# A change to a kernel

A Trainium2 kernel in raw Bass. Each change is traced through the code before it is run; then its result is given, and at the end why.

## The inputs

The reference program's inputs, by name, type and shape:

~~~text
L0_attn_x: float32 [8, 512, 128]
L0_attn_w_qkv: float32 [128, 384]
L0_attn_w_out: float32 [128, 128]
L0_attn_b_out: float32 [128]
L0_ffn_w_gate: float32 [352, 128]
L0_ffn_w_up: float32 [352, 128]
L0_ffn_w_down: float32 [128, 352]
L1_attn_Wq: float32 [128, 128]
L1_attn_bq: float32 [128]
L1_attn_Wk: float32 [128, 128]
L1_attn_bk: float32 [128]
L1_attn_Wv: float32 [128, 128]
L1_attn_bv: float32 [128]
L1_attn_Wo: float32 [128, 128]
L1_attn_bo: float32 [128]
L1_ffn_Wr1: float32 [128, 32]
L1_ffn_br1: float32 [32]
L1_ffn_Wr2: float32 [32, 8]
L1_ffn_br2: float32 [8]
L1_ffn_Ws1: float32 [128, 512]
L1_ffn_bs1: float32 [512]
L1_ffn_Ws2: float32 [512, 128]
L1_ffn_bs2: float32 [128]
L1_ffn_We1: float32 [8, 128, 512]
L1_ffn_be1: float32 [8, 512]
L1_ffn_We2: float32 [8, 512, 128]
L1_ffn_be2: float32 [8, 128]
~~~

## The kernel

This version passes the check below. Parts that the changes do not touch are left out, as marked.

~~~python
import concourse.bass as bass
from concourse import mybir
from concourse.alu_op_type import AluOpType as ALU
from contextlib import ExitStack
FP32 = mybir.dt.float32
BF16 = mybir.dt.bfloat16
I32 = mybir.dt.int32
U32 = mybir.dt.uint32
ACT = mybir.ActivationFunctionType
AX = mybir.AxisListType
P = 128
B, T = 8, 512
NT = T // P
NH, HD = 16, 8
NP = 3
HALF = 64
EARLY = 4
VW = HD + 1
HG = 4
F0 = 352
FC = [(0, 128), (128, 128), (256, 96)]
QB = 16
E, FE = 8, 512
EC = FE // P
EPS = 1e-5
SCALE = 1.0 / float(HD) ** 0.5
SLOTS = 16
NEX = 2
NMX = 3
TWO_ONES = 1.0 + 127 * 2.0 ** -16
TS = 256
CAP = B * T + TS
ROWS = E * CAP
XW = P + 2
PLANE = B * T + 1
FIRST_TILE = 0
FIRST_UNITS, FIRST_NEXT = 12, 6
FIRST_SHIFT = 3
NTILE = 2 * B * T // TS + E - 1
NFULL = -(-(2 * (B - 1) * T - E * (TS - 1)) // TS)
WROW = FE + EC * P + EC
NW = 4
LAST = B - 1
def head(g, j):
    return (g // 2 * HG + j) * 2 + g % 2
def main_rows(u):
    return slice(u * HALF, u * HALF + HALF)
def rest_rows(u):
    return slice(HALF - HD, HALF) if u else slice(HALF, HALF + HD)
def max_row(u, a):
    return HALF - HD - 2 + a if u else HALF + HD + a
def score_rows(u):
    return slice(0, P) if u else slice(0, HALF + HD + 2)
def phase(l, b):
    if l == 0:
        return max(0, 2 * b - 1)
    return 2 * b + 2 if b < LAST else 2 * B - 1
class Banks:
    def __init__(self, n):
        self.n = n
        self.place = {}
    def take(self, name):
        self.place[name] = len(self.place)
        return self.at(name)
    def at(self, name):
        i = self.place[name]
        return i % self.n, i // self.n
def two_layers(nc, x, w_qkv, w_out0, b_out0, w_gate, w_up, w_down, wqT, wkT, wvT, woT, bq, bk, bv, bo,
               wr1, br1, wr2, br2, w1s, b1s, w2s, wmoe, b2, scratch, rest, xsort, y2, base, out):
    ctx = ExitStack()
    with ctx:
        def sb(name, shape, dt=FP32):
            return ctx.enter_context(nc.sbuf_tensor(name, shape, dt))
        def sem(name):
            return ctx.enter_context(nc.semaphore(name))
# ... lines 76 to 117 left out
        x1 = sb("x1", [P, NT, P])
        macc = sb("macc", [P, 2, NT, P])
        hqT = sb("hqT", [P, 3, T])
        xq, att = sb("xq", [P, NT, P]), sb("att", [P, NT, P])
# ... lines 122 to 130 left out
        gsum, gpair, e2 = sb("gsum", [P, NT]), sb("gpair", [P, NT, 2]), sb("e2", [P, NT])
        tg = sb("tg", [P, B, 2, NT])
        oh = sb("oh", [P, B, 2, NT, E])
        mask = sb("mask", [P, NT + 1, E], BF16)
        wa, wb = sb("wa", [P, NT, E]), sb("wb", [P, NT, E])
        w9 = sb("w9", [P, NT, E + 1])
        w9T = sb("w9T", [E + 1, T])
        count = sb("count", [P, E])
        place, picked = sb("place", [P, NT, E]), sb("picked", [P, 2, NT, E])
        pos = sb("pos", [P, B, 2, NT])
        pos_i = sb("pos_i", [P, B, 2, NT], I32)
        tiles_i, tiles = sb("tiles_i", [P, E], I32), sb("tiles", [P, E])
        n_exp, ends, begins = sb("n_exp", [P, E]), sb("ends", [P, E]), sb("begins", [P, E])
        taken, skip = sb("taken", [P, E]), sb("skip", [P, E])
        one8 = sb("one8", [P, E])
        t_exp, t_row = sb("t_exp", [P, NTILE]), sb("t_row", [P, NTILE])
        w_row, x_row = sb("w_row", [P, NTILE], I32), sb("x_row", [P, NTILE], I32)
        end_row = sb("end_row", [P, E], I32)
        plane = [sb("plane0", [P, 2]), sb("plane1", [P, 2])]
        no_token = [sb("no_token0", [P, 2]), sb("no_token1", [P, 2])]
        aside = sb("aside", [P, NTILE, 2])
        y_row = sb("y_row", [P, NTILE, 2], I32)
        spare = [qs[0][:, :, :].rearrange("p h t -> p (h t)").bitcast(FP32), ks[0][:, :, :].rearrange("p h t -> p (h t)").bitcast(FP32)]
        wbuf = [spare[i // 2][:, i % 2 * WROW:(i % 2 + 1) * WROW] for i in range(NW)]
        xg = [spare[i][:, 2 * WROW:2 * WROW + 2 * XW].rearrange("p (h c) -> p h c", c=XW) for i in range(2)]
        xgT = [spare[i][:, 2 * WROW + 2 * XW:2 * WROW + 2 * XW + 2 * P] for i in range(2)]
        yo = [spare[i][:, 2 * WROW + 2 * XW + 2 * P:2 * WROW + 2 * XW + 4 * P] for i in range(2)]
        hm = [work[:, 0:EC * TS].rearrange("p (c t) -> p c t", c=EC),
              h_sb[:, :, :].rearrange("p t f -> p (t f)")[:, 0:EC * TS].rearrange("p (c t) -> p c t", c=EC)]
        over_tiles = [spare[i][:, 2 * WROW + 2 * XW + 4 * P:2 * WROW + 2 * XW + 4 * P + NTILE * E].rearrange("p (i e) -> p i e", e=E)
                      for i in range(2)]
        after, used = over_tiles
        zeros = spare[0][:, 4096 - 2 * XW:4096].rearrange("p (h c) -> p h c", c=XW)
        yb = [spare[i][:, 0:2 * T].rearrange("p (c t d) -> p c t d", c=2, t=NT) for i in range(2)]
        fb = [spare[i][:, 2 * T:3 * T].rearrange("p (t d) -> p t d", t=NT) for i in range(2)]
        ring_bank = ctx.enter_context(nc.psum_tensor("ring", [P, 512], FP32))
        acc = ctx.enter_context(nc.psum_tensor("sums", [P, 512], FP32))
        mx = [ctx.enter_context(nc.psum_tensor(f"mx{i}", [P, 2, 512], FP32)) for i in range(NMX)]
        ring, pairs, row_sets = Banks(1), Banks(NMX), Banks(1)
        ring_full, ring_free = sem("ring_full"), sem("ring_free")
        acc_free = sem("acc_free")
        mx_full = [sem(f"mx_full{i}") for i in range(NMX)]
        mx_free = [sem(f"mx_free{i}") for i in range(NMX)]
        weights_in, fp4_in, qkv0_in = sem("weights_in"), sem("fp4_in"), sem("qkv0_in")
        consts_set, vec_set = sem("consts_set"), sem("vec_set")
        fp4_done, ones_set = sem("fp4_done"), sem("ones_set")
        x_in = sem("x_in")
        var_ready = [sem("var_ready0"), sem("var_ready1")]
        rstd_ready = [sem("rstd_ready0"), sem("rstd_ready1")]
        xn_ready = [sem("xn_ready0"), sem("xn_ready1")]
        acc0_ready, macc_ready = sem("acc0_ready"), sem("macc_ready")
        qk_split, p3_ready = sem("qk_split"), sem("p3_ready")
        early_out, late_out = sem("early_out"), sem("late_out")
        max_in = [[sem(f"max_in{l}_{g}") for g in range(4)] for l in range(2)]
        stack_in = [[sem(f"stack_in{l}_{h}") for h in range(2)] for l in range(2)]
        rows_in = [[sem(f"rows_in{l}_{h}") for h in range(2)] for l in range(2)]
        pv_done = sem("pv_done")
        xq_ready, h_ready = sem("xq_ready"), sem("h_ready")
        rounded, fp4_scaled, first_ready = sem("rounded"), sem("fp4_scaled"), sem("first_ready")
        xq_scaled, h_scaled, high_ready = sem("xq_scaled"), sem("h_scaled"), sem("high_ready")
        lgd_ready, le_ready, gd_ready, e2_ready = sem("lgd_ready"), sem("le_ready"), sem("gd_ready"), sem("e2_ready")
        mask_ready, w9_ready, pos_ready = sem("mask_ready"), sem("w9_ready"), sem("pos_ready")
        scattered, zero_out, base_out = sem("scattered"), sem("zero_out"), sem("base_out")
        tiles_ready, y_row_ready, ends_ready = sem("tiles_ready"), sem("y_row_ready"), sem("ends_ready")
        w_in = [sem(f"w_in{i}") for i in range(NW)]
        xg_in = [sem(f"xg_in{i}") for i in range(2)]
        y_out = [sem("y_out0"), sem("y_out1")]
        yb_in, fb_in, result_out = [sem("yb_in0"), sem("yb_in1")], [sem("fb_in0"), sem("fb_in1")], sem("result_out")
        summed = sem("summed")
        N_WEIGHT_DMAS, N_FP4_DMAS = 18, 7
        N_EARLY, N_LATE = 16 * 4, 16 * 6
        N_MAX, N_STACK, N_ROWS = 16 * 2, 16 * 8, 16 * 4
        def wait(eng, s, value):
            if value > 0:
                eng.wait_ge(s, value)
        def ring_read(eng, name):
            eng.wait_ge(ring_free, ring.at(name)[1] + 1)
        def pair_read(eng, name):
            p, before = pairs.at(name)
            eng.wait_ge(mx_free[p], before + 1)
        def slot_of(l, b, k):
            return phase(l, b) * SLOTS + k
        def fp4_piece(n):
            start = n * 3 * P
            return work[:, start:min(start + 3 * P, 6 * P + F0)]
        def fp4_binade(n):
            return ex[:, 0, n, 0:fp4_piece(n).shape[1]]
        def units_a(b, k):
            if b == 1:
                first, last = FIRST_SHIFT, SLOTS - FIRST_SHIFT
                return [(1, 0, u) for u in ([k - first] if first <= k < last else [2 * k - SLOTS, 2 * k - SLOTS + 1] if k >= last else [])]
            if b >= 1:
                return [(1, b - 1, k)]
            if k < SLOTS - FIRST_UNITS:
                return [(0, 0, FIRST_UNITS + k)]
            return [(0, 1, k - FIRST_NEXT)] if k >= FIRST_NEXT else []
        def units_b(b, k):
            if b == 0:
                return [(0, 1, SLOTS - FIRST_NEXT + k)] if k < FIRST_NEXT else []
            return [(0, b + 1, k)] if b < LAST else []
        def rows_before(l, b):
            if l == 0:
                return (1, b - 1) if b >= 2 else (0, b)
            return (0, b + 2) if b < LAST else (1, LAST)
        block = ctx.enter_context(nc.Block())
        @block.tensor
        def _(pe):
            def to_ring(name):
                _, before = ring.take(name)
                wait(pe, ring_free, before)
                return ring_bank
            def transpose_tiles(name, src, cols=P):
                bank = to_ring(name)
                for t in range(NT):
                    done = pe.transpose(bank[0:cols, t * P:(t + 1) * P], src(t), ident[:, :])
                done.then_inc(ring_full, 1)
            def product(name, lhsT, rhs, rows=P, width=T):
                bank = to_ring(name)
                pe.matmul(bank[0:rows, 0:width], lhsT, rhs, start=True, stop=True).then_inc(ring_full, 1)
            def token_product(name, src, w, width=P):
                bank = to_ring(name)
                for t in range(NT):
                    done = pe.matmul(bank[:, t * width:(t + 1) * width], src[:, t * P:(t + 1) * P], w, start=True, stop=True)
                done.then_inc(ring_full, 1)
            def to_pair(name):
                p, before = pairs.take(name)
                wait(pe, mx_free[p], before)
                return mx[p], mx_full[p]
            def norm0(b):
                pe.wait_ge(xn_ready[0], b + 1)
                transpose_tiles(("xT0", b), lambda t: xn[0][:, t, :])
            def q0(b):
                ring_read(pe, ("xT0", b))
                product(("q0", b), wqkv_sb[:, 0:P], xnT[0][:, :])
            def k0(b):
                product(("k0", b), wqkv_sb[:, P:2 * P], xnT[0][:, :])
            def v0(b):
                token_product(("v0", b), xnT[0], wqkv_sb[:, 2 * P:3 * P])
            def quantized_x(b):
                pe.wait_ge(xq_ready, b + 1)
                transpose_tiles(("xqT", b), lambda t: xq[:, t, :])
# ... lines 272 to 281 left out
            def up_pair(b, i):
                bank, full = to_pair(("up", b, i))
                for j in range(2):
                    t = 2 * i + j
                    done = pe.matmul(bank[:, j, 0:F0], xqT[:, t * P:(t + 1) * P], wuT[:, :], start=True, stop=True)
                done.then_inc(full, 1)
            def ffn_hidden(b, c):
                if c == 0:
                    pe.wait_ge(h_ready, b * 2 + 2)
                    if b == 0:
                        ring_read(pe, "wd")
                f, n = FC[c]
                transpose_tiles(("hT", b, c), lambda t: h_sb[:, t, f:f + n], cols=n)
# ... lines 295 to 311 left out
            def max_rows(l, b, half):
                u = half * 8 + 7
                for i in range(2):
                    pair_read(pe, ("M", l, b, u, i))
                row_sets.take((l, b, half))
                transpose_tiles(("m", l, b, half), lambda t: nm[l][:, t, half * 8:half * 8 + 8], cols=NH // 2)
# ... lines 318 to 340 left out
            def flush_sums():
                while pending:
                    weighted_sums(*pending.pop())
# ... lines 344 to 350 left out
            def attention_transposed(l, b):
                ring_read(pe, ("oT", l, b, 2))
                transpose_tiles(("aT", l, b), lambda t: att[:, t, :])
            def attention_out(l, b):
                ring_read(pe, ("aT", l, b))
                token_product(("out", l, b), attT, wo_sb[l][:, :])
            def norm1(b):
                pe.wait_ge(xn_ready[1], b + 1)
                transpose_tiles(("xT1", b), lambda t: xn[1][:, t, 0:P])
            def q1(b):
                ring_read(pe, ("xT1", b))
                product(("q1", b), wq1_sb[:, :], xnT[1][:, :])
            def k1(b):
                product(("k1", b), wk1_sb[:, :], xnT[1][:, :])
            def v1(b):
                token_product(("v1", b), xnT[1], wv1_sb[:, :])
            def router_hidden(b):
                product(("r1", b), wr1_sb[:, :], xnT[1][:, :], rows=32)
            def router_logits(b):
                ring_read(pe, ("r1", b))
                token_product(("lg", b), r1_sb, wr2_sb[:, :], width=E)
            def shared_hidden(b, i):
                bank, full = to_pair(("H", b, i))
                for j in range(2):
                    c = 2 * i + j
                    done = pe.matmul(bank[:, j, :], w1_sb[:, c * P:(c + 1) * P], xnT[1][:, :], start=True, stop=True)
                done.then_inc(full, 1)
# ... lines 378 to 386 left out
            def gates_transposed(b):
                pe.wait_ge(w9_ready, b + 1)
                transpose_tiles(("wT", b), lambda t: w9[:, t, :], cols=E + 1)
# ... lines 390 to 398 left out
            def tile_in(i):
                pe.wait_ge(xg_in[i % 2], (i // 2 + 1) * 16)
                bank = to_ring(("T", i))
                for h in range(2):
                    done = pe.transpose(bank[:, h * P:(h + 1) * P], xg[i % 2][:, h, 0:P], ident[:, :])
                done.then_inc(ring_full, 1)
            def tile_hidden(i):
                pe.wait_ge(w_in[i % NW], (i // NW + 1) * 16)
                ring_read(pe, ("T", i))
                bank, full = to_pair(("TH", i))
                for c in range(EC):
                    done = pe.matmul(bank[:, c // 2, c % 2 * TS:(c % 2 + 1) * TS], wbuf[i % NW][:, c * P:(c + 1) * P], xgT[i % 2],
                                     start=True, stop=True)
                done.then_inc(full, 1)
            def tile_out(i):
                pair_read(pe, ("TH", i))
                bank, full = to_pair(("TO", i))
                for h in range(2):
                    for c in range(EC):
                        done = pe.matmul(bank[:, 0, h * P:(h + 1) * P], hm[i % 2][:, c, h * P:(h + 1) * P],
                                         wbuf[i % NW][:, FE + c * P:FE + (c + 1) * P], start=c == 0, stop=c == EC - 1)
                done.then_inc(full, 1)
            def work_a(b, k, place):
# ... lines 422 to 556 left out
            def gate_weights(name, n):
                pe.wait_ge(fp4_done, n + 1)
                bank = to_ring(name)
                for c, (f, m) in enumerate(FC):
                    done = pe.transpose(bank[:, f:f + m], work[0:m, (3 * n + c) * P:(3 * n + c + 1) * P], ident[0:m, 0:m])
                done.then_inc(ring_full, 1)
            def down_weights():
                pe.wait_ge(fp4_done, 3)
                bank = to_ring("wd")
                for c, (f, m) in enumerate(FC):
                    done = pe.transpose(bank[0:m, c * P:(c + 1) * P], work[:, 6 * P + f:6 * P + f + m], ident[:, :])
                done.then_inc(ring_full, 1)
# ... lines 569 to 619 left out
        def _(act):
            def from_ring(name):
                act.wait_ge(ring_full, ring.at(name)[1] + 1)
                return ring_bank
            def from_pair(name):
                p, before = pairs.at(name)
                act.wait_ge(mx_full[p], before + 1)
                return mx[p], mx_free[p]
            def copy_out(name, dst, rows=P, width=T):
                bank = from_ring(name)
                act.copy(dst, bank[0:rows, 0:width]).then_inc(ring_free, 1)
            def values0(b):
                bank = from_ring(("v0", b))
                wait(act, pv_done, slot_of(0, b - 1, SLOTS) if b else 0)
                act.copy(vs[0][:, :, :, VW:VW + HD].rearrange("p t h d -> p (t h) d"),
                         bank[:, :].rearrange("p (n d) -> p n d", d=HD)).then_inc(ring_free, 1)
            def qk_out(l, b, m):
                s = phase(l, b)
                wait(act, p3_ready, s)
                wait(act, early_out, s * N_EARLY)
                wait(act, late_out, s * N_LATE)
                bank = from_ring((f"q{l}" if m == 0 else f"k{l}", b))
                if l == 0:
# ... lines 643 to 647 left out
            def load_table(function, n):
                act.activation(table_out[:, n:n + 1], minus_half[:, 0:1], function)
# ... lines 650 to 664 left out
            def exponentials(l, b, k, i):
                s = slot_of(l, b, k)
                if i == 0:
                    wait(act, pv_done, s - NEX + 1)
                bank, free = from_pair(("E", l, b, k, i))
                act.activation(ex[:, s % NEX, 2 * i:2 * i + 2, :], bank[:, :, :], ACT.Exp, scale=SCALE).then_inc(free, 1)
            def sums_out(l, b, n):
                act.wait_ge(pv_done, slot_of(l, b, 8 * n + 8))
                act.copy(pv_sb[:, n, :], acc[:, :]).then_inc(acc_free, 1)
            def max_rows(l, b, half):
                layer, batches = rows_before(l, b)
                wait(act, rows_in[layer][half], batches * N_ROWS)
                bank = from_ring(("m", l, b, half))
                act.copy(nm_hl[:, half, 0, :], bank[0:NH // 2, :]).then_inc(high_ready, 1)
            def router_hidden(b):
                bank = from_ring(("r1", b))
                act.activation(r1_sb[:, :], bank[0:32, :], ACT.Relu, bias=br1_sb[:, 0:1]).then_inc(ring_free, 1)
            def router_exp(b):
                act.wait_ge(lgd_ready, b + 1)
                act.activation(le[:, :, :], le[:, :, :], ACT.Exp).then_inc(le_ready, 1)
            def router_tanh(b):
                act.wait_ge(gd_ready, b + 1)
                act.activation(e2[:, :], e2[:, :], ACT.Tanh, scale=0.25).then_inc(e2_ready, 1)
            def tile_hidden(i):
                bank, free = from_pair(("TH", i))
                for c in range(EC):
                    done = act.activation(hm[i % 2][:, c, :], bank[:, c // 2, c % 2 * TS:(c % 2 + 1) * TS], ACT.Silu,
                                          bias=wbuf[i % NW][:, FE + EC * P + c:FE + EC * P + c + 1])
                done.then_inc(free, 1)
            def work_a(b, k, place):
# ... lines 695 to 829 left out
        def _(dve):
            def from_ring(name):
                dve.wait_ge(ring_full, ring.at(name)[1] + 1)
                return ring_bank
            def from_pair(name):
                p, before = pairs.at(name)
                dve.wait_ge(mx_full[p], before + 1)
                return mx[p], mx_free[p]
            def norm_stats(l, b):
                src = x_sb if l == 0 else x1
                if l == 0:
                    dve.wait_ge(x_in, b * 16 + 16)
                wait(dve, xn_ready[l], b)
                dve.drain()
                for t in range(NT):
                    dve.bn_stats(stats[l][:, t, :], src[:, t, :])
            def norm_moments(l, b):
                dve.drain()
                for t in range(NT):
                    dve.bn_aggr(mv[l][:, t, :], stats[l][:, t, :])
                dve.drain()
                dve.tensor_scalar(veps[l][:, :], mv[l][:, :, 1], EPS, None, ALU.add).then_inc(var_ready[l], 1)
            def split_second(l, b):
                dve.wait_ge(first_ready, 2 * phase(l, b) + 2)
                ring_read(dve, (f"k{l}", b))
                dve.tensor_tensor(qk_f[:, :, :], qk_f[:, :, :], parts[:, 0, :, :], ALU.subtract)
            def split_third():
                dve.drain()
                dve.tensor_copy(parts[:, 1, :, :], qk_f[:, :, :]).then_inc(qk_split, 1)
            def values1(b):
                bank = from_ring(("v1", b))
                wait(dve, pv_done, slot_of(1, b - 1, SLOTS) if b else 0)
                dve.tensor_tensor(vs[1][:, :, :, VW:VW + HD], bank[:, :].rearrange("p (t h d) -> p t h d", t=NT, d=HD),
                                  bv_sb[:, :].rearrange("p (h d) -> p h d", d=HD).unsqueeze(1).broadcast_to([P, NT, NH, HD]),
                                  ALU.add).then_inc(ring_free, 1)
            def quantize_maxima(src, n):
                s3 = src.rearrange("p (k q) -> p k q", q=QB)
                dve.tensor_reduce(amax[:, 0:n // QB], s3, AX.X, ALU.max, apply_absolute_value=True)
            def quantize_scales(n, qsc):
# ... lines 869 to 875 left out
            def per_block(a, n):
                return a[:, 0:n // QB].unsqueeze(2).broadcast_to([P, n // QB, QB])
            def quantize_scaled(dst, src, n):
                s3, d3 = src.rearrange("p (k q) -> p k q", q=QB), dst.rearrange("p (k q) -> p k q", q=QB)
                dve.drain()
                dve.tensor_tensor(d3, s3, per_block(qrs, n), ALU.mult)
            def quantize_binades(dst, n, e2d):
                dve.drain()
                return dve.tensor_scalar(e2d.bitcast(I32), dst.bitcast(I32), 0x7F800000, None, ALU.bitwise_and)
            def quantize_x(b, step):
                src = xn[0][:, :, :].rearrange("p t c -> p (t c)")
                dst = xq[:, :, :].rearrange("p t c -> p (t c)")
                if step == 0:
                    dve.wait_ge(xn_ready[0], b + 1)
                    dve.drain()
                    quantize_maxima(src, T)
                if step == 1:
                    wait(dve, h_ready, 2 * b - 1)
                    quantize_scales(T, qsc[0])
                if step == 2:
                    wait(dve, ring_full, ring.at(("xqT", b - 1))[1] + 1 if b else 0)
                    quantize_scaled(dst, src, T)
                if step == 3:
                    wait(dve, h_ready, 2 * b)
                    quantize_binades(dst, T, binade[:, 0:T]).then_inc(xq_scaled, 1)
            def quantize_h(b, i, step):
                h = h_sb[:, 2 * i:2 * i + 2, :].rearrange("p t f -> p (t f)")
# ... lines 903 to 905 left out
                if step == 1:
                    wait(dve, xq_ready, b + 1)
                    quantize_scales(2 * F0, qsc[i])
                if step == 2:
                    quantize_scaled(h, h, 2 * F0)
                if step == 3:
                    wait(dve, h_ready, 2 * b + i)
                    quantize_binades(h, 2 * F0, binade[:, :]).then_inc(h_scaled, 1)
            def ffn_up(b, i):
                pair_read(dve, ("gate", b, i))
                bank, free = from_pair(("up", b, i))
                h = h_sb[:, 2 * i:2 * i + 2, :]
                dve.tensor_tensor(h, h, bank[:, :, 0:F0], ALU.mult).then_inc(free, 1)
            def ffn_down(b):
                bank = from_ring(("down", b))
                dve.wait_ge(acc0_ready, b + 1)
                a = acc0[:, b % 2, :, :].rearrange("p t c -> p (t c)")
                dve.tensor_tensor(a, a, bank[:, :], ALU.add).then_inc(ring_free, 1)
            def maxima(l, b, u, i):
                g, t = u // NT, u % NT
                bank, free = from_pair(("M", l, b, u, i))
                h = 4 * g + 2 * i
                dve.tensor_reduce(nm[l][:, t, h:h + 2], bank[:, :, :], AX.X, ALU.max, negate=True).then_inc(free, 1)
            def max_rows(l, b, half):
                bank = from_ring(("m", l, b, half))
                dve.wait_ge(high_ready, row_sets.at((l, b, half))[1] + 1)
                dve.tensor_tensor(nm_hl[:, half, 1, :], bank[0:NH // 2, :], nm_hl[:, half, 0, :], ALU.subtract).then_inc(ring_free, 1)
# ... lines 933 to 940 left out
            def add_projection(l, b):
                bank = from_ring(("out", l, b))
                if l == 0:
                    wait(dve, macc_ready, b)
                    wait(dve, xn_ready[1], b)
                    dst, res = x1[:, :, :], acc0[:, b % 2, :, :]
                else:
                    dst = res = macc[:, b % 2, :, :]
                dve.drain()
                dve.tensor_tensor(dst.rearrange("p t c -> p (t c)"), res.rearrange("p t c -> p (t c)"),
                                  bank[:, :], ALU.add).then_inc(ring_free, 1)
            def router_sort(b):
# ... lines 953 to 960 left out
            def router_choice(b):
                for t in range(NT):
                    dve.max_index(lidx[:, t, :], lsort[:, t, :], lg[:, t, :])
                dve.drain()
                dve.tensor_copy(lidxf[:, :, :], lidx[:, :, :])
            def router_hits(b):
# ... lines 967 to 971 left out
                dve.drain()
                wait(dve, ring_full, ring.at(("rank", b - 1))[1] + 1 if b else 0)
                dve.tensor_tensor(mask[:, 0:NT, :], oh[:, b, 0, :, :], oh[:, b, 1, :, :], ALU.add).then_inc(mask_ready, 1)
            def gate_difference(b):
# ... lines 976 to 983 left out
            def router_weights(b):
                dve.wait_ge(e2_ready, b + 1)
                dve.tensor_scalar(tg[:, b, 0, :], e2[:, :], 0.5, 0.5, ALU.mult, ALU.add)
                dve.tensor_scalar(tg[:, b, 1, :], e2[:, :], -0.5, 0.5, ALU.mult, ALU.add)
                dve.drain()
                for c, w in ((0, wa), (1, wb)):
                    dve.tensor_tensor(w[:, :, :], oh[:, b, c, :, :], tg[:, b, c, :].unsqueeze(2).broadcast_to([P, NT, E]), ALU.mult)
                dve.drain()
                wait(dve, ring_full, ring.at(("wT", b - 1))[1] + 1 if b else 0)
                dve.tensor_tensor(w9[:, :, 1:E + 1], wa[:, :, :], wb[:, :, :], ALU.add).then_inc(w9_ready, 1)
            def places(b):
# ... lines 995 to 1005 left out
            def shared_out(b):
                bank = from_ring(("o", b))
                dve.wait_ge(macc_ready, b + 1)
                m = macc[:, b % 2, :, :].rearrange("p t c -> p (t c)")
                dve.tensor_tensor(m, m, bank[:, :], ALU.add).then_inc(ring_free, 1)
            def tile_table(part):
# ... lines 1012 to 1016 left out
                def over(a):
                    return a[:, :].unsqueeze(1).broadcast_to([P, n, E])
# ... lines 1019 to 1064 left out
                    dve.tensor_scalar(row, row, taken[:, 0:1], None, ALU.add)
                    dve.drain()
                dve.tensor_scalar(row, row, float(TS), None, ALU.mult)
                dve.drain()
                dve.scalar_tensor_tensor(row, expert, float(CAP), row, ALU.mult, ALU.add)
                dve.drain()
                dve.tensor_scalar(x_row[:, columns], row, count[:, E - 1:E], None, ALU.min).then_inc(tiles_ready, 1)
            def tile_in(i):
                bank = from_ring(("T", i))
                dve.tensor_copy(xgT[i % 2], bank[:, 0:TS]).then_inc(ring_free, 1)
                dve.tensor_scalar(plane[i % 2][:, :], xg[i % 2][:, :, P + 1], t_exp[:, i:i + 1], float(PLANE), ALU.not_equal, ALU.mult)
                dve.scalar_tensor_tensor(no_token[i % 2][:, :], xg[i % 2][:, :, P], 0.0, aside[:, i, :], ALU.is_equal, ALU.mult)
                dve.drain()
                dve.tensor_tensor(plane[i % 2][:, :], plane[i % 2][:, :], xg[i % 2][:, :, P], ALU.add)
                dve.drain()
                dve.tensor_tensor(y_row[:, i, :], plane[i % 2][:, :], no_token[i % 2][:, :], ALU.add).then_inc(y_row_ready, 1)
            def tile_out(i):
                bank, free = from_pair(("TO", i))
                wait(dve, y_out[i % 2], i // 2 * 32)
                dve.tensor_copy(yo[i % 2], bank[:, 0, 0:TS]).then_inc(free, 1)
            def tile_step(i):
                if i == 0:
                    tile_in(0)
                if i + 1 < NTILE:
                    tile_in(i + 1)
                if i >= 1:
                    tile_out(i - 1)
            def combine(b):
                if b < LAST:
                    dve.wait_ge(fb_in[b % 2], 16 * (b // 2 + 1))
                    dst = fb[b % 2]
                else:
                    dve.drain()
                    dst = macc[:, LAST % 2, :, :]
                dve.wait_ge(yb_in[b % 2], 32 * (b // 2 + 1))
                for c in range(2):
                    for t in range(NT):
                        done = dve.scalar_tensor_tensor(dst[:, t, :], yb[b % 2][:, c, t, :], tg[:, b, c, t:t + 1], dst[:, t, :],
                                                        ALU.mult, ALU.add)
                    if c == 0:
                        dve.drain()
                done.then_inc(summed, 1)
            def work_a(b, k, place):
                at = (k, place)
                if b <= LAST:
                    if at == ((0, "d") if b else (SLOTS - FIRST_UNITS, "a")):
                        max_rows(0, b, 1)
                    if at == (1, "m"):
                        quantize_h(b, 1, 0)
                    if at == (2, "m"):
                        quantize_h(b, 1, 1)
                    if at == (2, "c"):
                        quantize_h(b, 1, 2)
                    if at == (5, "m"):
                        quantize_h(b, 1, 3)
                    if at == (14, "a"):
                        ffn_down(b)
                if 1 <= b < LAST:
                    if at == (3 if b > 1 else 6, "c"):
                        split_second(0, b + 1)
                    if at == (4 if b > 1 else 7, "m"):
                        split_third()
                if b + 1 <= LAST:
                    if at == (12, "m"):
                        quantize_x(b + 1, 0)
                    if at == (13, "m"):
                        quantize_x(b + 1, 1)
# ... lines 1132 to 1303 left out
        def _(pool):
            def normalize(l, b):
                src = x_sb if l == 0 else x1
                pool.wait_ge(var_ready[l], b + 1)
                pool.tensor_tensor(rstd[l][:, :], veps[l][:, :], minus_half[:, :], ALU.pow).then_inc(rstd_ready[l], 1)
# ... lines 1309 to 1317 left out
                for t in range(NT):
                    done = pool.tensor_scalar(xn[l][:, t, 0:P], src[:, t, :], mv[l][:, t, 0:1], rstd[l][:, t:t + 1], ALU.subtract, ALU.mult)
                done.then_inc(xn_ready[l], 1)
            def residual0(b):
                if b >= 2:
                    ring_read(pool, ("out", 0, b - 2))
                pool.tensor_tensor(acc0[:, b % 2, :, :], x_sb[:, :, :], bo_sb[0][:, :].unsqueeze(1).broadcast_to([P, NT, P]),
                                   ALU.add).then_inc(acc0_ready, 1)
            def residual1(b):
                if b >= 2:
                    pool.wait_ge(base_out, 16 * (b - 1))
                pool.tensor_tensor(macc[:, b % 2, :, :], x1[:, :, :], bo_sb[1][:, :].unsqueeze(1).broadcast_to([P, NT, P]),
                                   ALU.add).then_inc(macc_ready, 1)
            def third_part(l, b):
                pool.wait_ge(qk_split, phase(l, b) + 1)
                for m in range(2):
                    done = pool.tensor_tensor(parts[:, 2, m, :], qk_f[:, m, :], parts[:, 1, m, :], ALU.subtract)
                done.then_inc(p3_ready, 1)
            def per_block(a, n):
                return a[:, 0:n // QB].unsqueeze(2).broadcast_to([P, n // QB, QB])
# ... lines 1338 to 1345 left out
            def round_x(b):
                pool.wait_ge(xq_scaled, b + 1)
                round_and_scale(xq[:, :, :].rearrange("p t c -> p (t c)"), T, binade[:, 0:T], qsc[0], xq_ready, 3 * b + 3 if b else 1)
            def round_h(b, i):
                pool.wait_ge(h_scaled, 2 * b + i + 1)
                round_and_scale(h_sb[:, 2 * i:2 * i + 2, :].rearrange("p t f -> p (t f)"), 2 * F0, binade[:, :], qsc[i], h_ready, 3 * b + 4 + i)
            def round_weights(n):
                pool.wait_ge(fp4_scaled, n + 1)
                w = fp4_piece(n)
                round_and_scale(w, w.shape[1], fp4_binade(n), qsc[1 + n], fp4_done, n + 1 if n else 0)
            def scatter(b):
                pool.wait_ge(pos_ready, b + 1)
                for c in range(2):
                    for t in range(NT):
                        pool.indirect_dma_start(out=xsort[:, :], out_offset=bass.IndirectOffsetOnAxis(ap=pos_i[:, b, c, t:t + 1], axis=0),
                                                in_=xn[1][:, t, :], in_offset=None).then_inc(scattered, 16)
            def scatter_results(i):
                pool.wait_ge(y_row_ready, i + 1)
                pair_read(pool, ("TO", i))
                for h in range(2):
                    pool.indirect_dma_start(out=y2[:, :], out_offset=bass.IndirectOffsetOnAxis(ap=y_row[:, i, h:h + 1], axis=0),
                                            in_=yo[i % 2][:, h * P:(h + 1) * P], in_offset=None).then_inc(y_out[i % 2], 16)
            def set_ones(l):
                for n, (rows, first, value) in enumerate([(qs[l][0:HALF], 1, 0.0), (ks[l][0:32], 1, 0.0),
                                                          (ks[l][32:HALF], 1, TWO_ONES), (ks[l][HALF:HALF + 32], 0, TWO_ONES)]):
                    pool.memset(rows[:, first:NH:2, :].bitcast(FP32), value).then_inc(ones_set, 1)
                    pool.wait_ge(ones_set, l * 4 + n + 1)
            pool.memset(work[:, :], 0.0).then_inc(consts_set, 1)
# ... lines 1374 to 1376 left out
            pool.affine_select(out=ident[:, :], in_=ident[:, :], compare_op=ALU.not_equal, fill=1.0,
                               base=0, pattern=[[-1, P]], channel_multiplier=1).then_inc(consts_set, 1)
            pool.affine_select(out=upper_f[:, :], in_=upper_f[:, :], compare_op=ALU.is_gt, fill=0.0,
                               base=0, pattern=[[1, P]], channel_multiplier=-1)
            pool.iota(iota8[:, :], pattern=[[1, E]], base=0, channel_multiplier=0, allow_small_or_imprecise_dtypes=True)
            pool.iota(ebase[:, :], pattern=[[CAP, E]], base=0, channel_multiplier=0, allow_small_or_imprecise_dtypes=True)
            pool.iota(iota_t[:, :], pattern=[[1, NTILE]], base=0, channel_multiplier=0, allow_small_or_imprecise_dtypes=True)
            pool.iota(aside[:, :, :], pattern=[[2 * TS, NTILE], [2 * P, 2]], base=2 * PLANE, channel_multiplier=2,
                      allow_small_or_imprecise_dtypes=True)
            pool.iota(token[:, :], pattern=[[P, NT]], base=0, channel_multiplier=1,
                      allow_small_or_imprecise_dtypes=True).then_inc(consts_set, 1)
            pool.memset(minus_half[:, :], -0.5).then_inc(consts_set, 1)
# ... lines 1389 to 1396 left out
            normalize(0, 1)
            residual0(1)
            round_weights(1)
            round_weights(2)
            third_part(0, 1)
            pool.wait_ge(p3_ready, 2)
            set_ones(1)
            round_h(0, 0)
            for b in range(B):
                if 1 < b < LAST:
                    third_part(0, b + 1)
                round_h(b, 1)
                if b == 1:
                    third_part(0, 2)
                if b >= 1:
                    scatter(b - 1)
                if b + 1 <= LAST:
                    round_x(b + 1)
                normalize(1, b)
                residual1(b)
                if b + 2 <= LAST:
                    normalize(0, b + 2)
                    residual0(b + 2)
                if b + 1 <= LAST:
                    round_h(b + 1, 0)
                third_part(1, b)
            scatter(LAST)
            for i in range(NTILE):
                scatter_results(i)
            pool.wait_ge(result_out, 16 * B)
        @block.sync
        def _(sp):
            def load_x(b):
                if b >= 1:
                    sp.wait_ge(acc0_ready, b)
                    sp.wait_ge(xn_ready[0], b)
                sp.dma_start(x_sb[:, :, :], x[b].rearrange("(t p) c -> p t c", p=P)).then_inc(x_in, 16)
            def by_row(l, b, m):
                return scratch[b % 2, l, m].rearrange("h (d n) t -> (h d) n t", n=8)
            def store_early(l, b):
                sp.wait_ge(qk_split, phase(l, b) + 1)
                q, k = by_row(l, b, 0), by_row(l, b, 1)
                for i in range(2):
                    sp.dma_start(q[:, 2 * i:2 * i + 2, :], parts[:, i:i + 1, 0, :].broadcast_to([P, 2, T])).then_inc(early_out, 16)
                    sp.dma_start(k[:, 2 * i:2 * i + 2, :], parts[:, 0:2, 1, :]).then_inc(early_out, 16)
            def store_late(l, b):
                sp.wait_ge(p3_ready, phase(l, b) + 1)
                q, k = by_row(l, b, 0), by_row(l, b, 1)
                sp.dma_start(q[:, 4:6, :], parts[:, 0:2, 0, :]).then_inc(late_out, 16)
                sp.dma_start(q[:, 6:8, :], parts[:, 2:3, 0, :].broadcast_to([P, 2, T])).then_inc(late_out, 16)
                sp.dma_start(k[:, 4:6, :], parts[:, 2:3, 1, :].broadcast_to([P, 2, T])).then_inc(late_out, 16)
                sp.dma_start(k[:, 6:8, :], parts[:, 0:2, 1, :]).then_inc(late_out, 16)
                for m in range(2):
                    sp.dma_start(rest[b % 2, l, m].rearrange("h d t -> (h d) t"), parts[:, NP - 1, m, :]).then_inc(late_out, 16)
            def load_max(l, b, groups=range(4)):
                sp.wait_ge(early_out, (phase(l, b) + 1) * N_EARLY)
                for g in groups:
                    if b >= 1:
                        p, before = pairs.at(("M", l, b - 1, g * NT + NT - 1, 1))
                        sp.wait_ge(mx_full[p], before + 1)
                    for m, dst in ((0, qm[l]), (1, km[l])):
                        src = scratch[b % 2, l, m, 4 * g:4 * g + 4].rearrange("h (d n) t -> (h d) n t", n=8)
                        sp.dma_start(dst[:, g, :], src[:, 0:EARLY, :]).then_inc(max_in[l][g], 16)
            def load_stacks(l, b, half):
                if half == 0:
                    sp.wait_ge(late_out, (phase(l, b) + 1) * N_LATE)
                if b >= 1:
                    sp.wait_ge(pv_done, slot_of(l, b - 1, 8 * half + 8))
                for m, dst in ((1, ks[l]), (0, qs[l])):
                    for u in range(2):
                        heads = slice(half * 8 + u, half * 8 + 8, 2)
                        sp.dma_start(dst[main_rows(u), heads, :], scratch[b % 2, l, m, heads].rearrange("h r t -> r h t")).then_inc(stack_in[l][half], 16)
                        sp.dma_start(dst[rest_rows(u), heads, :], rest[b % 2, l, m, heads].rearrange("h d t -> d h t")).then_inc(stack_in[l][half], 16)
            def load_rows(l, b, half):
                ring_read(sp, ("m", l, b, half))
                for a in range(2):
                    for u in range(2):
                        r = max_row(u, a)
                        sp.dma_start(qs[l][r:r + 1, half * 8 + u:half * 8 + 8:2, :], nm_hl[u:NH // 2:2, half, a, :]).then_inc(rows_in[l][half], 16)
            def clear_behind(e):
                end = sp.value_load(end_row[0:1, e:e + 1], min_val=0, max_val=ROWS - TS)
                sp.dma_start(xsort[bass.ds(end, TS), :].rearrange("(h p) c -> p h c", p=P), zeros).then_inc(zero_out, 16)
            def fetch_weights(i):
                first = sp.value_load(w_row[0:1, i:i + 1], min_val=0, max_val=(E - 1) * P)
                if i >= NW:
                    p, before = pairs.at(("TO", i - NW))
                    sp.wait_ge(mx_full[p], before + 1)
                sp.dma_start(wbuf[i % NW], wmoe[bass.ds(first, P), :]).then_inc(w_in[i % NW], 16)
            def fetch_tokens(i):
                first = sp.value_load(x_row[0:1, i:i + 1], min_val=0, max_val=ROWS - TS)
                if i >= 2:
                    sp.wait_ge(ring_full, ring.at(("T", i - 2))[1] + 1)
                    sp.wait_ge(y_row_ready, i - 1)
                sp.dma_start(xg[i % 2], xsort[bass.ds(first, TS), :].rearrange("(h p) c -> p h c", p=P)).then_inc(xg_in[i % 2], 16)
            def store_base(b):
                ring_read(sp, ("out", 1, b))
                sp.dma_start(base[b].rearrange("(t p) c -> p t c", p=P), macc[:, b % 2, :, :]).then_inc(base_out, 16)
            def store_result(b):
                if b < LAST:
                    sp.wait_ge(summed, b + 1)
                else:
                    ring_read(sp, ("out", 1, b))
                src = fb[b % 2] if b < LAST else macc[:, LAST % 2, :, :]
                sp.dma_start(out[b].rearrange("(t p) c -> p t c", p=P), src).then_inc(result_out, 16)
            load_x(0)
            sp.dma_start(wqkv_sb[:, :], w_qkv).then_inc(qkv0_in, 16)
            for dst, src in [(wo_sb[0][:, :], w_out0), (wo_sb[1][:, :], woT),
                             (bo_sb[0][:, :], b_out0.partition_broadcast(P)), (bo_sb[1][:, :], bo.partition_broadcast(P)),
                             (wq1_sb[:, :], wqT), (wk1_sb[:, :], wkT), (wv1_sb[:, :], wvT),
                             (bqk_sb[:, 0:1], bq.rearrange("(p a) -> p a", a=1)),
                             (bqk_sb[:, 1:2], bk.rearrange("(p a) -> p a", a=1)),
                             (bv_sb[:, :], bv.partition_broadcast(P)),
                             (wr1_sb[:, :], wr1), (br1_sb[:, :], br1.rearrange("(p a) -> p a", a=1)),
                             (wr2_sb[:, :], wr2), (br2_sb[:, :], br2.partition_broadcast(P)),
                             (w1_sb[:, :], w1s), (b1_sb[:, :], b1s), (w2_sb[:, :, :], w2s), (b2_sb[:, :], b2)]:
                sp.dma_start(dst, src).then_inc(weights_in, 16)
            load_x(1)
            store_early(0, 0)
            load_max(0, 0)
            store_late(0, 0)
            sp.wait_ge(ones_set, 4)
            load_stacks(0, 0, 0)
            load_stacks(0, 0, 1)
            load_x(2)
            store_early(0, 1)
            load_max(0, 1, [0])
            load_rows(0, 0, 0)
            load_max(0, 1, [1])
            store_late(0, 1)
            load_max(0, 1, [2, 3])
            load_rows(0, 0, 1)
            for b in range(B + 1):
                if 1 <= b <= LAST:
# ... lines 1530 to 1559 left out
                    fetch_weights(1)
                    fetch_tokens(1)
                store_early(1, b)
                load_max(1, b)
                store_late(1, b)
                if b == 0:
                    sp.wait_ge(ones_set, 8)
                load_stacks(1, b, 0)
            for i in range(2, NTILE):
                if i == 4:
                    sp.wait_ge(ends_ready, 1)
                    for e in range(E):
                        clear_behind(e)
                if i == 8:
                    load_stacks(1, LAST, 1)
                if i == 12:
                    store_base(LAST - 1)
                    load_rows(1, LAST, 0)
                if i == NFULL - 1:
                    sp.wait_ge(tiles_ready, 2)
                if i == NFULL:
                    load_rows(1, LAST, 1)
                    sp.wait_ge(zero_out, 16 * E)
                    sp.wait_ge(scattered, 16 * 8 * B)
                fetch_weights(i)
                fetch_tokens(i)
            sp.wait_ge(y_out[0], 32 * ((NTILE + 1) // 2))
            sp.wait_ge(y_out[1], 32 * (NTILE // 2))
            for b in range(B):
                if b >= 2:
                    sp.wait_ge(summed, b - 1)
                for c in range(2):
                    first = c * PLANE + 1 + b * T
                    sp.dma_start(yb[b % 2][:, c, :, :], y2[first:first + T, :].rearrange("(t p) c -> p t c", p=P)).then_inc(yb_in[b % 2], 16)
                if b < LAST:
                    if b >= 2:
                        sp.wait_ge(result_out, 16 * (b - 1))
                    sp.wait_ge(base_out, 16 * (b + 1))
                    sp.dma_start(fb[b % 2], base[b].rearrange("(t p) c -> p t c", p=P)).then_inc(fb_in[b % 2], 16)
                if b >= 1:
                    store_result(b - 1)
            store_result(LAST)
def kernel(**inputs):
    import numpy as np
    import concourse.bacc as bacc
    from concourse.bass_utils import run_bass_kernel_spmd
    def a(name):
        return np.asarray(inputs[name])
    w1 = a("L1_ffn_We1")
    w2 = a("L1_ffn_We2").reshape(E, EC, P, P).transpose(0, 2, 1, 3).reshape(E, P, EC * P)
    b1 = a("L1_ffn_be1").reshape(E, EC, P).transpose(0, 2, 1)
    arrays = {
        "x": a("L0_attn_x"),
        "w_qkv": a("L0_attn_w_qkv"), "w_out0": a("L0_attn_w_out"), "b_out0": a("L0_attn_b_out"),
        "w_gate": a("L0_ffn_w_gate"), "w_up": a("L0_ffn_w_up"), "w_down": a("L0_ffn_w_down"),
        "wqT": a("L1_attn_Wq").T, "wkT": a("L1_attn_Wk").T, "wvT": a("L1_attn_Wv").T, "woT": a("L1_attn_Wo").T,
        "bq": a("L1_attn_bq"), "bk": a("L1_attn_bk"), "bv": a("L1_attn_bv"), "bo": a("L1_attn_bo"),
        "wr1": a("L1_ffn_Wr1"), "br1": a("L1_ffn_br1"), "wr2": a("L1_ffn_Wr2"), "br2": a("L1_ffn_br2"),
        "w1s": a("L1_ffn_Ws1"), "b1s": a("L1_ffn_bs1").reshape(EC, P).T,
        "w2s": a("L1_ffn_Ws2").reshape(EC, P, P).transpose(1, 0, 2),
        "wmoe": np.concatenate([w1, w2, b1], axis=2).reshape(E * P, WROW),
        "b2": np.concatenate([a("L1_ffn_bs2")[None], a("L1_ffn_be2")]),
    }
    arrays = {name: np.ascontiguousarray(v) for name, v in arrays.items()}
    nc = bacc.Bacc("TRN2", target_bir_lowering=False, num_devices=1)
    args = {name: nc.dram_tensor(name, v.shape, FP32, kind="ExternalInput").ap() for name, v in arrays.items()}
    scratch = nc.dram_tensor("scratch", (2, 2, 2, NH, HALF, T), BF16, kind="Internal").ap()
    rest = nc.dram_tensor("rest", (2, 2, 2, NH, HD, T), BF16, kind="Internal").ap()
    xsort = nc.dram_tensor("xsort", (ROWS, XW), FP32, kind="Internal").ap()
    y2 = nc.dram_tensor("y2", (3 * PLANE + 2 * NTILE * TS, P), FP32, kind="Internal").ap()
    base = nc.dram_tensor("base", (B, T, P), FP32, kind="Internal").ap()
    out = nc.dram_tensor("out", (B, T, P), FP32, kind="ExternalOutput").ap()
    two_layers(nc, **args, scratch=scratch, rest=rest, xsort=xsort, y2=y2, base=base, out=out)
    r = run_bass_kernel_spmd(nc, [arrays], core_ids=[0])
    return r.results[0]["out"]
~~~

## The check

Each version is built for the chip and then run in the instruction-level simulator with its race detector on. The run must end, and the outputs must be finite and agree with the reference within bounds. A version can fail by a data race, a semaphore race, a deadlock, NaN or inf, wrong values, a read of memory that it has not written, or a refusal by the build. The simulator fills memory that was never written with NaN and refuses most reads of bytes that still belong to an earlier tile. The race detector takes semaphore waits and drains, with what follows from them, as order. Queue order serves between TensorE's matmuls and transposes, except in the row-tile case below; on another engine it does not order a compute instruction's write after an earlier compute instruction's read, whatever the distance. It also counts as data races, when nothing orders them, two engines on one PSUM bank and 32-partition quadrant, reads included; two matmuls from different row tiles of one tiling mode into one bank and quadrant; and two Pool instructions in which different Q7 cores both read or both write the same 16 partitions, the cores being counted from each operand's start partition. A wait on an engine's compute instruction covers its earlier compute instructions. Most reads of SBUF or PSUM bytes last written under another tensor's name are refused, padding included.

## Change 1, to the kernel above

~~~diff
--- before.py
+++ after.py
@@ -39,7 +39,7 @@
 NTILE = 2 * B * T // TS + E - 1
 NFULL = -(-(2 * (B - 1) * T - E * (TS - 1)) // TS)
 WROW = FE + EC * P + EC
-NW = 4
+NW, NRES = 4, 4
 LAST = B - 1
 def head(g, j):
     return (g // 2 * HG + j) * 2 + g % 2
@@ -161,8 +161,9 @@
                       for i in range(2)]
         after, used = over_tiles
         zeros = spare[0][:, 4096 - 2 * XW:4096].rearrange("p (h c) -> p h c", c=XW)
-        yb = [spare[i][:, 0:2 * T].rearrange("p (c t d) -> p c t d", c=2, t=NT) for i in range(2)]
-        fb = [spare[i][:, 2 * T:3 * T].rearrange("p (t d) -> p t d", t=NT) for i in range(2)]
+        result = [spare[i % 2][:, i // 2 * 3 * T:(i // 2 + 1) * 3 * T] for i in range(NRES)]
+        yb = [result[i][:, 0:2 * T].rearrange("p (c t d) -> p c t d", c=2, t=NT) for i in range(NRES)]
+        fb = [result[i][:, 2 * T:3 * T].rearrange("p (t d) -> p t d", t=NT) for i in range(NRES)]
         ring_bank = ctx.enter_context(nc.psum_tensor("ring", [P, 512], FP32))
         acc = ctx.enter_context(nc.psum_tensor("sums", [P, 512], FP32))
         mx = [ctx.enter_context(nc.psum_tensor(f"mx{i}", [P, 2, 512], FP32)) for i in range(NMX)]
@@ -195,7 +196,8 @@
         w_in = [sem(f"w_in{i}") for i in range(NW)]
         xg_in = [sem(f"xg_in{i}") for i in range(2)]
         y_out = [sem("y_out0"), sem("y_out1")]
-        yb_in, fb_in, result_out = [sem("yb_in0"), sem("yb_in1")], [sem("fb_in0"), sem("fb_in1")], sem("result_out")
+        yb_in, fb_in = [sem(f"yb_in{i}") for i in range(NRES)], [sem(f"fb_in{i}") for i in range(NRES)]
+        result_out = [sem(f"result_out{i}") for i in range(NRES)]
         summed = sem("summed")
         N_WEIGHT_DMAS, N_FP4_DMAS = 18, 7
         N_EARLY, N_LATE = 16 * 4, 16 * 6
@@ -1091,15 +1093,15 @@
                     tile_out(i - 1)
             def combine(b):
                 if b < LAST:
-                    dve.wait_ge(fb_in[b % 2], 16 * (b // 2 + 1))
-                    dst = fb[b % 2]
+                    dve.wait_ge(fb_in[b % NRES], 16 * (b // NRES + 1))
+                    dst = fb[b % NRES]
                 else:
                     dve.drain()
                     dst = macc[:, LAST % 2, :, :]
-                dve.wait_ge(yb_in[b % 2], 32 * (b // 2 + 1))
+                dve.wait_ge(yb_in[b % NRES], 32 * (b // NRES + 1))
                 for c in range(2):
                     for t in range(NT):
-                        done = dve.scalar_tensor_tensor(dst[:, t, :], yb[b % 2][:, c, t, :], tg[:, b, c, t:t + 1], dst[:, t, :],
+                        done = dve.scalar_tensor_tensor(dst[:, t, :], yb[b % NRES][:, c, t, :], tg[:, b, c, t:t + 1], dst[:, t, :],
                                                         ALU.mult, ALU.add)
                     if c == 0:
                         dve.drain()
@@ -1423,7 +1425,8 @@
             scatter(LAST)
             for i in range(NTILE):
                 scatter_results(i)
-            pool.wait_ge(result_out, 16 * B)
+            for i in range(NRES):
+                pool.wait_ge(result_out[i], 16 * (B // NRES))
         @block.sync
         def _(sp):
             def load_x(b):
@@ -1491,13 +1494,22 @@
             def store_base(b):
                 ring_read(sp, ("out", 1, b))
                 sp.dma_start(base[b].rearrange("(t p) c -> p t c", p=P), macc[:, b % 2, :, :]).then_inc(base_out, 16)
+            def load_results(b):
+                wait(sp, summed, b - NRES + 1)
+                for c in range(2):
+                    first = c * PLANE + 1 + b * T
+                    sp.dma_start(yb[b % NRES][:, c, :, :], y2[first:first + T, :].rearrange("(t p) c -> p t c", p=P)).then_inc(yb_in[b % NRES], 16)
+            def load_base(b):
+                wait(sp, result_out[b % NRES], 16 * (b // NRES))
+                sp.wait_ge(base_out, 16 * (b + 1))
+                sp.dma_start(fb[b % NRES], base[b].rearrange("(t p) c -> p t c", p=P)).then_inc(fb_in[b % NRES], 16)
             def store_result(b):
                 if b < LAST:
                     sp.wait_ge(summed, b + 1)
                 else:
                     ring_read(sp, ("out", 1, b))
-                src = fb[b % 2] if b < LAST else macc[:, LAST % 2, :, :]
-                sp.dma_start(out[b].rearrange("(t p) c -> p t c", p=P), src).then_inc(result_out, 16)
+                src = fb[b % NRES] if b < LAST else macc[:, LAST % 2, :, :]
+                sp.dma_start(out[b].rearrange("(t p) c -> p t c", p=P), src).then_inc(result_out[b % NRES], 16)
             load_x(0)
             sp.dma_start(wqkv_sb[:, :], w_qkv).then_inc(qkv0_in, 16)
             for dst, src in [(wo_sb[0][:, :], w_out0), (wo_sb[1][:, :], woT),
@@ -1586,18 +1598,16 @@
             sp.wait_ge(y_out[0], 32 * ((NTILE + 1) // 2))
             sp.wait_ge(y_out[1], 32 * (NTILE // 2))
             for b in range(B):
-                if b >= 2:
-                    sp.wait_ge(summed, b - 1)
-                for c in range(2):
-                    first = c * PLANE + 1 + b * T
-                    sp.dma_start(yb[b % 2][:, c, :, :], y2[first:first + T, :].rearrange("(t p) c -> p t c", p=P)).then_inc(yb_in[b % 2], 16)
+                if b >= NRES:
+                    store_result(b - NRES)
+                load_results(b)
+                if b < NRES:
+                    load_base(b)
+            for b in range(NRES, B):
                 if b < LAST:
-                    if b >= 2:
-                        sp.wait_ge(result_out, 16 * (b - 1))
-                    sp.wait_ge(base_out, 16 * (b + 1))
-                    sp.dma_start(fb[b % 2], base[b].rearrange("(t p) c -> p t c", p=P)).then_inc(fb_in[b % 2], 16)
-                if b >= 1:
-                    store_result(b - 1)
+                    load_base(b)
+            for b in range(B - NRES, LAST):
+                store_result(b)
             store_result(LAST)
 def kernel(**inputs):
     import numpy as np
~~~

### Trace

1. Hunks in order.
 - Constants: `NRES` = 4 is added beside `NW` = 4.
 - Buffers: `yb` and `fb` go from two slots to four, cut from `result[i]`, which are slices of `spare[i % 2]`.
 - Semaphores: `yb_in` and `fb_in` grow to four each; `result_out` becomes a list of four.
 - DVE `combine`: slot `b % NRES`, thresholds on `b // NRES`.
 - Pool tail: four waits on `result_out[i]`.
 - SP: new `load_results` and `load_base`; `store_result` uses the new slot and semaphore; the final loop is split into three loops and a last store.

2. Extents. `spare[i]` is 16 heads × 512 bf16 = 16384 bytes, so 4096 fp32 columns. Slots 0 and 1 take columns 0:1536 of `spare[0]` and `spare[1]`; slots 2 and 3 take 1536:3072. Inside a slot `yb` is 1024 columns (2 × 4 × 128) and `fb` is 512 (4 × 128), so both rearranges divide. 3072 is inside 4096. No SBUF is added. The tensor name stays that of `qs[0]` or `ks[0]`, and `yb` and `fb` are filled by DMA under that same name before `combine` reads them.

3. What did columns 1536:3072 hold? `WROW` = 512 + 512 + 4 = 1028, so the odd `wbuf` of each spare is 1028:2056, `xg` 2056:2316, `xgT` 2316:2572, `yo` 2572:2828. `NTILE` = 32 + 7 = 39, so `after`/`used` take 312 columns, 2828:3140. `zeros` starts at 3836 and is untouched. Thus `yb[2]`, `yb[3]` (1536:2560) now land on weights, `xg` and most of `xgT`; `fb[2]`, `fb[3]` (2560:3072) land on the rest of `xgT`, on `yo` and on `after`/`used`. Four new overlaps must be closed.

4. Does anything still read those bytes at the first load? SP waits `y_out[0]` ≥ 32·20 and `y_out[1]` ≥ 32·19. Even tiles 0..38 number 20 and odd ones 19, each with two DMAs of 16, so both waits are full totals. All scatters out of `yo` have therefore landed.
 - Each scatter was issued after `pair_read(pool, ("TO", i))`, hence after DVE's copy into `yo`, hence after PE's `tile_out` matmuls, which are the last reads of `wbuf`.
 - PE's `tile_out` followed `pair_read(pe, ("TH", i))`, so the ACT bias reads of `wbuf` and PE reads of `xgT` are over too.
 - `xg` is read by PE transposes, which DVE awaited through `ring_full`, and by DVE itself before the `y_row_ready` increment that Pool awaits.
 - `after` and `used` belong to the tile-table work, partly left out. SP waits `tiles_ready` ≥ 2 before tile `NFULL - 1`, and the last printed increment follows the table arithmetic. A DVE completion covers earlier DVE instructions.
 The old loop had the same gate, and it is wide enough for the larger area.

5. First trips of SP. b = 0..3: `wait(sp, summed, b - NRES + 1)` has values -3, -2, -1, 0, so none is emitted. Each trip issues two `yb` DMAs and one `fb` DMA into a fresh slot. `load_base` skips `result_out` (16·0) and waits `base_out` ≥ 16, 32, 48, 64. Can a later base store make up one of those counts? `scatter_results` is behind every `residual1` on Pool, and `residual1(7)` waits `base_out` ≥ 96, six stores fully landed. SP's `y_out` wait follows Pool instructions issued after that, so bases 0..5 are already ordered.

6. Trips b = 4..7. `store_result(0)` waits `summed` ≥ 1 and stores `fb[0]` with `result_out[0]`. `load_results(4)` waits `summed` ≥ 1 and overwrites `yb[0]`, whose reader `combine(0)` made that increment. At b = 7 the values are `summed` ≥ 4, `fb[3]`, `yb[3]`. The write-after-read on `yb` is closed by `done.then_inc(summed, 1)` on the last DVE instruction.

7. Base reloads, b = 4, 5, 6: `wait(sp, result_out[b % NRES], 16 * (b // NRES))` asks 16 on slots 0, 1, 2. Only `store_result(b - 4)` has incremented those by then, since the second stores come later on SP. So the store DMA has finished reading `fb` before it is overwritten. `load_base(6)` needs `base_out` ≥ 112, seven stores, the total; store 6 was issued at i = 12.

8. DVE side. `combine(4)` waits `fb_in[0]` ≥ 32 and `yb_in[0]` ≥ 64; one and two DMAs per use give exactly that. `combine(6)`: `fb_in[2]` ≥ 32, met by `load_base(2)` and `load_base(6)`. `combine(7)`: `yb_in[3]` ≥ 64, no `fb`. Second-use DMAs are issued only after `summed` shows the first wait passed, so neither threshold can be met by mixed partial counts.

9. Can the new order lock up? SP at b = 7 needs `summed` ≥ 4. Combines 0..3 need only the loads of trips 0..3, all issued with no wait on `summed`. Combine 4 needs `load_base(4)`, which needs `store_result(0)`, already issued. Then the stores of 4, 5, 6 wait `summed` ≥ 5, 6, 7, with every load behind them. `combine(7)` needs nothing later from SP. Where DVE calls `combine` lies in left-out lines; nothing in SP's tail waits on anything except `summed`, the DMAs and the final ring read, so no printed cycle exists.

10. The last store. `store_result(LAST)` waits on the ring count of `("out", 1, 7)`, not on `summed` ≥ 8. Does it see `combine(7)`? That turns on whether the DVE projection follows the combine, which is left out. The SP line is unaltered, still comes after the store of batch 6 and its `summed` ≥ 7, and DVE's order is not in the diff. The change moves neither access relative to this wait.

11. Counting output stores: 0..3 in the main loop, 4..6 in the last loop, then 7. `result_out[i]` receives two stores each, slot 3 from batches 3 and 7. Pool's `16 * (B // NRES)` = 32 matches all four slots and needs both increments. Seven added semaphores are small against the 256 on the core, of which some are reserved.

12. Operands: `scalar_tensor_tensor` keeps its shapes and SBUF operands, and DMA shapes per slot are as before. Between c = 0 and c = 1 the `dve.drain()` remains. The start partition is 0 everywhere, so the VectorE warning of the Trainium skill about two inputs in different quadrants is not met.

13. Weighing: no fault appears. The riskiest new access is the first load into slots 2 and 3 over `xg`, `xgT`, `yo` and `after`/`used`, closed by the two full `y_out` waits. The next is the `fb` reload, closed by the per-slot `result_out` wait. The forecast is a pass, with residual doubt on left-out lines only.

Verdict before the run: it passes the check (chance of passing: 93 in 100).

### Result

The version passed the check. It also gave the right result on a Trainium2 chip.

## Why change 1 passed

A near version failed with a semaphore race:

~~~text
SemaphoreRace: SP (I-15591) waits for semaphore $183 result_out >= 16, which can be met by SP (I-15571) (incremented it to 16) and also by SP (I-15586) (incremented it to 64): on hardware the wait may pass after either.
~~~

From that version to this one:

~~~diff
--- before.py
+++ after.py
@@ -198,5 +198,5 @@
         y_out = [sem("y_out0"), sem("y_out1")]
         yb_in, fb_in = [sem(f"yb_in{i}") for i in range(NRES)], [sem(f"fb_in{i}") for i in range(NRES)]
-        result_out = sem("result_out")
+        result_out = [sem(f"result_out{i}") for i in range(NRES)]
         summed = sem("summed")
         N_WEIGHT_DMAS, N_FP4_DMAS = 18, 7
@@ -1426,5 +1426,6 @@
             for i in range(NTILE):
                 scatter_results(i)
-            pool.wait_ge(result_out, 16 * B)
+            for i in range(NRES):
+                pool.wait_ge(result_out[i], 16 * (B // NRES))
         @block.sync
         def _(sp):
@@ -1500,5 +1501,5 @@
                     sp.dma_start(yb[b % NRES][:, c, :, :], y2[first:first + T, :].rearrange("(t p) c -> p t c", p=P)).then_inc(yb_in[b % NRES], 16)
             def load_base(b):
-                wait(sp, result_out, 16 * (b - NRES + 1))
+                wait(sp, result_out[b % NRES], 16 * (b // NRES))
                 sp.wait_ge(base_out, 16 * (b + 1))
                 sp.dma_start(fb[b % NRES], base[b].rearrange("(t p) c -> p t c", p=P)).then_inc(fb_in[b % NRES], 16)
@@ -1509,5 +1510,5 @@
                     ring_read(sp, ("out", 1, b))
                 src = fb[b % NRES] if b < LAST else macc[:, LAST % 2, :, :]
-                sp.dma_start(out[b].rearrange("(t p) c -> p t c", p=P), src).then_inc(result_out, 16)
+                sp.dma_start(out[b].rearrange("(t p) c -> p t c", p=P), src).then_inc(result_out[b % NRES], 16)
             load_x(0)
             sp.dma_start(wqkv_sb[:, :], w_qkv).then_inc(qkv0_in, 16)
~~~

The easiest place to break is the reload of `fb[b % NRES]` in `load_base(4)` to `load_base(6)`. The DMA must not land while `store_result(b - NRES)` still reads that slot.

All of `store_result(0)` to `store_result(3)` are issued in the main loop before `load_base(4)`. The near version shared one `result_out` and waited `16 * (b - NRES + 1)`: 16, 32, 48. With four stores in flight the semaphore can climb to 64, and increments of a later store can fill 16. The message says this: the wait for 16 can be met by the increment to 16 and by the one to 64. Its instructions are likely store 0, store 3 and the reload for batch 4.

`wait(sp, result_out[b % NRES], 16 * (b // NRES))` prevents it. When slot 0 is awaited, only store 0 has been issued on its semaphore; store 4 comes after every reload. The DMA page of the Trainium skill gives the rule: one semaphore per in-flight slot.

The kernel before the change kept one semaphore safely. Its `16 * (b - 1)` came before `store_result(b - 1)`, so it was the total of all stores issued.

The trace in hindsight. The forecast was right. Step 7 decided it: on each slot only store b - 4 counts before the reload, and the near version's message shows what a shared count would do. Step 13 ranked this second, behind the first loads into slots 2 and 3.

Step 3's "Four new overlaps" holds: of the five regions it lists, the weights were already overlapped by the old slots, whose columns 0:1536 cover the even `wbuf` and the odd one from 1028, and `xg`, `xgT`, `yo` and `after`/`used` are new. Its column numbers hold when recounted, and step 4 treats all five.

Step 4 on `after`/`used`, step 5 on when bases 0 to 5 are stored, step 9 on where `combine` is called and step 10 on the last projection rest partly on left-out lines. The pass settles those doubts for the simulator's schedule and its race detector; the chip run gave the right result.

To carry over. When a ring of buffers is deepened so that several store DMAs are in flight before the first slot is reused, check that each reuse wait asks for the total issued on its semaphore by then, or that every further store already issued is ordered after the stores the wait counts. Otherwise a threshold below that total on a shared semaphore can be filled by a later store, while one semaphore per slot keeps it exact here.
